# A change to a kernel

A Trainium2 kernel in raw Bass. Each change is traced through the code before it is run; then its result is given, and at the end why.

## The inputs

From the reference program:

~~~python
kernel_name = 'mk_adaln_d1_jaxref_r4_0bc225'
~~~

The reference program's inputs, by name, type and shape:

~~~text
L0_attn_x: float32 [8, 2048, 256]
L0_attn_w_qkv: float32 [256, 1536]
L0_attn_b_qkv: float32 [1536]
L0_attn_w_fc: float32 [512, 256]
L0_attn_b_fc: float32 [256]
L0_attn_gamma: float32 [256]
L0_attn_beta: float32 [256]
L0_ffn_W_r: float32 [256, 256]
L0_ffn_W_k: float32 [256, 256]
L0_ffn_W_v: float32 [256, 256]
L0_ffn_mu_r: float32 [256]
L0_ffn_mu_k: float32 [256]
L0_c: float32 [8, 256]
L0_wmod: float32 [256, 1536]
~~~

## The kernel

This version passes the check below. Parts that the changes do not touch are left out, as marked.

~~~python
from contextlib import ExitStack
import concourse.bass as bass
from concourse import mybir
F32 = mybir.dt.float32
F32R = mybir.dt.float32r
ALU = mybir.AluOpType
ACT = mybir.ActivationFunctionType
AX = mybir.AxisListType.X
P = 128
def adaln_block(nc, x, w_qkv, b_qkv, w_fc, b_fc, gamma, beta, w_r, w_k, w_v, mu_r, mu_k, c, wmod, out):
    B, L, D = x.shape
    HD = w_fc.shape[0]
    DX = 64
    H = HD // DX
    KD = D // P
    NP = H // 2
    CT = 512
    CH = L // CT
    NT = CT // P
    LAST = D - 1
    QK = 2 * HD
    SM_SCALE = float(DX) ** -0.5
    EPS_LN, EPS_ATT = 1e-5, 1e-6
    assert (KD, NP, NT, CH) == (2, 4, 4, 4)
    x_v = x.rearrange("b (j t p) d -> b j p t d", p=P, t=NT)
    out_v = out.rearrange("b (j t p) d -> b j p t d", p=P, t=NT)
    with ExitStack() as ctx:
        def sb(name, shape):
            return ctx.enter_context(nc.sbuf_tensor(name, shape, F32))
        def part(name, shape):
            return ctx.enter_context(nc.sbuf_tensor(name, shape, F32R))
        def bank(name):
            return ctx.enter_context(nc.psum_tensor(name, [P, 512], F32))
        def sem(name):
            return ctx.enter_context(nc.semaphore(name))
        gram = bank("gram")
        tr = [bank(f"tr{h}") for h in range(KD)]
        att = [bank(f"att{q}") for q in range(2)]
        work = [bank(f"work{w}") for w in range(3)]
        def r_banks(alone):
            return (att[0], att[1]) if alone else (work[2], work[0])
        def k_banks(alone):
            return (gram, work[2]) if alone else (work[1], work[2])
        ident = sb("ident", [P, P])
        ident_c = sb("ident_c", [P, KD, D])
        last_c = sb("last_c", [P, D])
        neg_half, half, quarter, minus_one, eps_att = (
            sb(n, [P, NT]) for n in ("neg_half", "half", "quarter", "minus_one", "eps_att"))
        wqkv_sb = sb("wqkv_sb", [P, KD, 3 * HD])
        wqk_last = sb("wqk_last", [P, QK])
        bv_col = sb("bv_col", [P, NP])
        wfc_c = sb("wfc_c", [P, NP, D])
        w_rk_hi = part("w_rk_hi", [P, 2, KD, D])
        w_rk_lo = part("w_rk_lo", [P, 2, KD, D])
        w_v_t = sb("w_v_t", [P, KD, D])
        mu_col = sb("mu_col", [P, 2, KD])
        wv_t = sb("wv_t", [P, NP, D])
        th_c = sb("th_c", [P, KD * B])
        silu_u = sb("silu_u", [P, KD * B])
        silu = sb("silu", [P, KD * B])
        mod_col = sb("mod_col", [P, 8, B])
        vb_col = sb("vb_col", [P, NP, B])
        col8 = sb("col8", [B, 2])
        fc_mean = sb("fc_mean", [P, NP])
        scratch = nc.dram_tensor("row_scratch", [B, 5 * D + QK], F32)
# ... lines 66 to 82 left out
        attn = sb("attn", [P, NP, P])
        m_sb = sb("m_sb", [P, KD, D])
        x_in = sb("x_in", [P, CH, NT, D])
        xb = sb("xb", [P, CH, NT, D])
        z = sb("z", [P, 2, NT, D])
        z_t = sb("z_t", [P, CH, KD, CT])
        st_a = sb("st_a", [P, CH, NT, 6])
        ag_a = sb("ag_a", [P, CH, 8, NT])
# ... lines 91 to 93 left out
        t_buf = sb("t_buf", [P, NT, D])
        x2 = sb("x2", [P, CH, NT, D])
# ... lines 96 to 107 left out
        def y_buf(j, alone):
            return x_in[:, j] if alone else y[:, j % 2]
        def mixed(j, alone):
            return (z_t[:, 2 * j - CH], z_t[:, 2 * j - CH + 1]) if alone and j >= CH // 2 else (xr[:], xk)
# ... lines 112 to 114 left out
        NR = 5 * D + QK
        CB, CA, QB, GB = 0, D, 2 * D, 2 * D + QK
# ... lines 117 to 183 left out
        xb_ready = sem("xb_ready")
# ... lines 185 to 188 left out
        t_done = sem("t_done")
        x2_ready = sem("x2_ready")
# ... lines 191 to 196 left out
        h2_ready = sem("h2_ready")
# ... lines 198 to 212 left out
        ro_ready = sem("ro_ready")
        y_ready = sem("y_ready")
        y_stored = [sem(f"y_stored{s}") for s in range(2)]
        def wait_past(eng, semaphore, count):
            if not isinstance(count, int) or count > 0:
                eng.wait_ge(semaphore, count)
        block = ctx.enter_context(nc.Block())
        @block.sync
        def _(sp):
            def load_x(b, j):
                sp.dma_start(x_in[:, j], x_v[b, j]).then_inc(x_loaded[j], 16)
            def load_ca(b):
                src = scratch[b, CA:CA + D].partition_broadcast(P)
                sp.dma_start(rows[:, 3], src).then_inc(ca_loaded, 16)
                sp.dma_start(wqk_aug[P - 1:P, KD - 1, :], scratch[b, QB:QB + QK].unsqueeze(0)).then_inc(edge_loaded, 16)
                sp.dma_start(res[P - 1:P, KD - 1, :], scratch[b, CB:CB + D].unsqueeze(0)).then_inc(edge_loaded, 16)
            def load_gates(b):
                src = scratch[b, GB:GB + 2 * D].partition_broadcast(P)
                sp.dma_start(rows[:, 0:2].rearrange("p r d -> p (r d)"), src).then_inc(gates_loaded, 16)
            def load_gb(b):
                src = scratch[b, GB + 2 * D:NR].partition_broadcast(P)
                sp.dma_start(rows[:, 2], src).then_inc(gb_loaded, 16)
            def next_x(b, j):
                sp.wait_ge(z_ready, CH * (b - 1) + j + 1)
                sp.wait_ge(xb_ready, CH * (b - 1) + j + 1)
                load_x(b, j)
            def next_ca(b):
                sp.wait_ge(m_ready, b)
                sp.wait_ge(wv_ready, b)
                load_ca(b)
            def next_gates(b):
                sp.wait_ge(xb_ready, CH * b)
                sp.wait_ge(now_step, 3 * b - 2)
                load_gates(b)
            def next_gb(b):
                sp.wait_ge(now_ready, b)
                load_gb(b)
            def store_y(b, j, alone=False):
                sp.wait_ge(y_ready, CH * b + j + 1)
                sp.dma_start(out_v[b, j], y_buf(j, alone)).then_inc(y_stored[j % 2], 16)
            def row_steps(b, first):
# ... lines 254 to 301 left out
        def _(pool):
# ... lines 303 to 336 left out
            def rstd_a(b, j):
                layernorm_factors(CH * b + j, st_a[:, j], ag_a[:, j], st_a_done, ag_a_step, rs_a_ready, EPS_LN)
            def rstd_2(b, j):
                i, ag = CH * b + j, ag_2[:, j % 2]
                layernorm_factors(i, st_2[:, j % 2], ag, st_2_done, ag_2_step, rs_2_step, EPS_LN)
                nc.gpsimd.tensor_tensor(ag[:, 0], ag[:, 3], minus_one[:], ALU.mult).then_inc(rs_2_step, 1)
                pool.wait_ge(rs_2_step, 2 * i + 2)
                nc.gpsimd.tensor_tensor(ag[:, 1], ag[:, 0], ag[:, 7], ALU.mult).then_inc(rs_2_ready, 1)
            def rstd_o(b, j):
                i, s = CH * b + j, j % 2
                pool.wait_ge(ssq_ready, i + 1)
                nc.gpsimd.tensor_tensor(ve_o[:, s], ssq[:, s], eps_att[:], ALU.add).then_inc(ve_o_done, 1)
                pool.wait_ge(ve_o_done, i + 1)
                nc.gpsimd.tensor_tensor(rs_o[:, s], ve_o[:, s], neg_half[:], ALU.pow).then_inc(rs_o_ready, 1)
            def make_xb(b, j, first=False):
                pool.wait_ge(x_loaded[j], 16 * (b + 1))
                pool.wait_ge(gates_loaded, 16 * (b + 1))
                if not first:
                    pool.wait_ge(x2_ready, CH * (b - 1) + j + 1)
                nc.gpsimd.tensor_tensor(xb[:, j], x_in[:, j], rows[:, 1].unsqueeze(1).to_broadcast([P, NT, D]),
                                        ALU.add).then_inc(xb_ready, 1)
            def prep_wv(b):
                pool.wait_ge(ca_loaded, 16 * (b + 1))
                wait_past(pool, m_ready, b)
                nc.gpsimd.tensor_tensor(wv_aug[:], wv_t[:], rows[:, 3].unsqueeze(1).to_broadcast([P, NP, D]),
                                        ALU.mult).then_inc(wv_step, 1)
                pool.wait_ge(wv_step, 2 * b + 1)
                nc.gpsimd.tensor_tensor(wv_aug[:, :, 0:LAST], wv_aug[:, :, 0:LAST],
                                        wv_aug[:, :, LAST:D].to_broadcast([P, NP, LAST]), ALU.subtract).then_inc(wv_step, 1)
                pool.wait_ge(wv_step, 2 * b + 2)
                nc.gpsimd.tensor_copy(wv_aug[:, :, LAST], vb_col[:, :, b]).then_inc(wv_ready, 1)
            def low_xk(b, j, alone=False):
                i = CH * b + j
                pool.wait_ge(xk_hi_ready, i + 1)
                nc.gpsimd.tensor_tensor(xk_lo[:], mixed(j, alone)[1], xk_hi[:].bitcast(F32), ALU.subtract).then_inc(xk_lo_ready, 1)
            def add_y(b, j, alone=False):
                i, y_j = CH * b + j, y_buf(j, alone)
                pool.wait_ge(ro_ready, 2 * i + 2)
                nc.gpsimd.tensor_tensor(y_j, y_j, x2[:, j], ALU.add).then_inc(y_ready, 1)
            def row_steps(b, first, far):
                n = b + 1
                rstd_o(b, 0)
                if not first:
                    low_xk(b - 1, 3)
                    add_y(b - 1, 2)
                rstd_2(b, 0)
                if first:
                    rstd_o(b, 1)
                    rstd_a(n, 2)
                    rstd_2(b, 1)
                    low_xk(b, 0)
                    rstd_o(b, 2)
                    rstd_a(n, 3)
                    make_xb(n, 0)
                else:
                    prep_wv(n)
                    rstd_o(b, 1)
                    make_xb(n, 0)
                    rstd_2(b, 1)
                    make_xb(n, 1)
                    low_xk(b, 0)
                    rstd_o(b, 2)
                    add_y(b - 1, 3)
                rstd_2(b, 2)
                if first:
                    make_xb(n, 1)
                make_xb(n, 2)
                rstd_o(b, 3)
                low_xk(b, 1)
                if first:
                    prep_wv(n)
                rstd_2(b, 3)
                make_xb(n, 3)
                add_y(b, 0)
                if far:
                    rstd_a(n + 1, 0)
                low_xk(b, 2)
                if far:
                    rstd_a(n + 1, 1)
                add_y(b, 1)
                if far:
                    rstd_a(n + 1, 2)
                    rstd_a(n + 1, 3)
            def last_row(b):
                rstd_o(b, 0)
                low_xk(b - 1, 3)
                add_y(b - 1, 2)
                rstd_2(b, 0)
                rstd_o(b, 1)
                rstd_o(b, 2)
                rstd_2(b, 1)
                add_y(b - 1, 3)
                rstd_o(b, 3)
                low_xk(b, 0)
                rstd_2(b, 2)
                low_xk(b, 1)
                rstd_2(b, 3)
                low_xk(b, 2, alone=True)
                add_y(b, 0)
                low_xk(b, 3, alone=True)
                for j in range(1, CH):
                    add_y(b, j, alone=True)
            build_constants()
            for j in range(CH):
                rstd_a(0, j)
            pool.wait_ge(w_copied, 2)
            pool.wait_ge(vb_ready, 1)
            prep_wv(0)
            for j in range(CH):
                make_xb(0, j, first=True)
            rstd_a(1, 0)
            rstd_a(1, 1)
            row_steps(0, True, True)
            with pool.Fori(1, B - 2) as b:
                row_steps(b, False, True)
            row_steps(B - 2, False, False)
            last_row(B - 1)
        @block.scalar
        def _(act):
            def load_weights():
                act.dma_start(bqk8, b_qkv[0:QK].partition_broadcast(B)).then_inc(bias_loaded, 16)
                act.dma_start(bfc8, b_fc.partition_broadcast(B)).then_inc(bias_loaded, 16)
# ... lines 459 to 468 left out
            def tanh_c():
                act.wait_ge(c_turned, 1)
                nc.scalar.activation(th_c[:], work[0][:, 0:KD * B], ACT.Tanh, scale=0.5).then_inc(c_tanh, 1)
            def copy_weights(first, dsts):
                for n, (dst, src) in enumerate(dsts):
                    act.wait_ge(w_turned, first + n + 1)
                    nc.scalar.activation(dst.rearrange("p a d -> p (a d)"), src[:], ACT.Copy).then_inc(w_copied, 1)
            def copy_z_t(b, j):
                i = CH * b + j
                for h in range(KD):
                    act.wait_ge(z_turned, 2 * i + h + 1)
                    nc.scalar.activation(z_t[:, j, h], tr[h][:], ACT.Copy).then_inc(z_t_ready, 1)
            def copy_gram(b):
                act.wait_ge(z_used, CH * (b + 1))
                nc.scalar.activation(g_sb[:, 0], gram[:, 0:D], ACT.Copy)
                nc.scalar.activation(g_sb[:, 1, P:D], gram[:, D:D + P], ACT.Copy).then_inc(g_up_ready, 1)
            def copy_gram_low(b):
                act.wait_ge(gram_turned, b + 1)
                nc.scalar.activation(g_sb[:, 1, 0:P], gram[:, D + P:2 * D], ACT.Copy).then_inc(g_ready, 1)
            def copy_gq(b):
                for m in range(KD):
                    act.wait_ge(gq_done, 2 * b + m + 1)
                    nc.scalar.activation(gq[:, m], att[m][:], ACT.Copy).then_inc(gq_ready, 1)
            def exps(b):
                act.wait_ge(s_dif_ready, b + 1)
                nc.scalar.activation(s_exp[:], s_dif[:], ACT.Exp, scale=SM_SCALE).then_inc(exp_done, 1)
            def copy_pv(b):
                for g in range(2):
                    act.wait_ge(pv_done, 2 * b + g + 1)
                    nc.scalar.activation(pv_t[:, 2 * g:2 * g + 2].rearrange("p n d -> p (n d)"), att[g][:],
                                         ACT.Copy).then_inc(pv_ready, 1)
            def squares(b, j):
                i, s = CH * b + j, j % 2
                if j == CH - 1:
                    wait_past(act, y_ready, CH * b)
                for t in range(NT):
                    if t % 2 == 0:
                        act.wait_ge(att_done, 2 * i + t // 2 + 1)
                    sq = nc.scalar.activation(x2[:, j, t], att[t // 2][:, (t % 2) * D:(t % 2 + 1) * D], ACT.Square,
                                              scale=float(D) ** -0.5, accum_out=ssq[:, s, t:t + 1])
                sq.then_inc(ssq_ready, 1)
            def copy_h2(b, j):
                i = CH * b + j
                for h in range(KD):
                    act.wait_ge(z2_turned, 2 * i + h + 1)
                    nc.scalar.activation(h2t[:, h, 1 + j * CT:1 + (j + 1) * CT], tr[h][:], ACT.Identity,
                                         bias=mod_now[:, h:h + 1], scale=mod_now[:, 2 + h:3 + h]).then_inc(h2_ready, 1)
            def split_xr(b, j, alone=False):
                i = CH * b + j
                wait_past(act, r_done, 2 * i)
                act.wait_ge(xr_mixed, i + 1)
                nc.scalar.activation(xr_hi[:], mixed(j, alone)[0], ACT.Copy).then_inc(xr_hi_ready, 1)
            def split_xk(b, j, alone=False):
                i = CH * b + j
                wait_past(act, k_done, 2 * i)
                act.wait_ge(xk_mixed, i + 1)
                nc.scalar.activation(xk_hi[:], mixed(j, alone)[1], ACT.Copy).then_inc(xk_hi_ready, 1)
            def take_r(b, j, alone=False):
                i, y_j = CH * b + j, y_buf(j, alone)
                if not alone:
                    wait_past(act, y_stored[j % 2], 16 * (2 * b + j // 2))
                for q in range(2):
                    act.wait_ge(r_done, 2 * i + q + 1)
                    nc.scalar.activation(y_j[:, 2 * q:2 * q + 2].rearrange("p t d -> p (t d)"), r_banks(alone)[q][:],
                                         ACT.Tanh, scale=0.5).then_inc(th_ready, 1)
            def take_k(b, j, alone=False, halves=(0, 1)):
                i = CH * b + j
                for h in halves:
                    k = k_banks(alone)[h]
                    act.wait_ge(k_done, 2 * i + h + 1)
                    nc.scalar.activation(k[:], k[:], ACT.Relu).then_inc(k_pos_ready, 1)
                    act.wait_ge(k_pos_ready, 2 * i + h + 1)
                    nc.scalar.activation(k[:], k[:], ACT.Square).then_inc(k_sq_ready, 1)
                    act.wait_ge(k_sq_ready, 2 * i + h + 1)
                    nc.scalar.activation(k_hi[:, h], k[:], ACT.Copy).then_inc(k_hi_ready, 1)
            def prep_base_qk(b):
                act.wait_ge(prep_step, 2 * b + 2)
                for k in range(KD):
                    n = P if k < KD - 1 else P - 1
                    nc.scalar.activation(wqk_aug[0:n, k], wqk_last[0:n], ACT.Copy, scale=neg_d[0:n])
                    ins = nc.scalar.activation(res[0:n, k], ident_c[0:n, k], ACT.Copy, scale=d_now[0:n, k:k + 1])
                ins.then_inc(prep_base, 1)
            def make_z2(b, j):
                i, s = CH * b + j, j % 2
                act.wait_ge(rs_2_ready, i + 1)
                for t in range(NT):
                    ins = nc.scalar.activation(z2[:, t], x2[:, j, t], ACT.Identity, bias=ag_2[:, s, 1, t:t + 1],
                                               scale=ag_2[:, s, 7, t:t + 1])
                ins.then_inc(z2_ready, 1)
            def row_steps(b, first):
                n = b + 1
                squares(b, 0)
                copy_z_t(n, 0)
                prep_base_qk(n)
                if first:
                    squares(b, 1)
                    copy_z_t(n, 1)
                    make_z2(b, 0)
                else:
                    take_r(b - 1, 3)
                    take_k(b - 1, 3)
                    make_z2(b, 0)
                    squares(b, 1)
                    copy_z_t(n, 1)
                copy_h2(b, 0)
                split_xr(b, 0)
                split_xk(b, 0)
                squares(b, 2)
                copy_z_t(n, 2)
                take_r(b, 0)
                make_z2(b, 1)
                take_k(b, 0)
                copy_h2(b, 1)
                squares(b, 3)
                make_z2(b, 2)
                split_xr(b, 1)
                split_xk(b, 1)
                copy_z_t(n, 3)
                copy_gram(n)
                copy_gram_low(n)
                copy_h2(b, 2)
                take_r(b, 1)
                take_k(b, 1)
                copy_gq(n)
                split_xr(b, 2)
                split_xk(b, 2)
                make_z2(b, 3)
                exps(n)
                take_r(b, 2)
                take_k(b, 2, halves=(0,))
                copy_pv(n)
                take_k(b, 2, halves=(1,))
                copy_h2(b, 3)
                split_xr(b, 3)
                split_xk(b, 3)
            def last_row(b):
                squares(b, 0)
                take_r(b - 1, 3)
                take_k(b - 1, 3)
                squares(b, 1)
                make_z2(b, 0)
                squares(b, 2)
                copy_h2(b, 0)
                make_z2(b, 1)
                split_xr(b, 0)
                squares(b, 3)
                split_xk(b, 0)
                copy_h2(b, 1)
                make_z2(b, 2)
                take_r(b, 0)
                take_k(b, 0, halves=(0,))
                split_xr(b, 1)
                take_k(b, 0, halves=(1,))
                split_xk(b, 1)
                copy_h2(b, 2)
                make_z2(b, 3)
                take_r(b, 1, alone=True)
                split_xr(b, 2, alone=True)
                take_k(b, 1, alone=True, halves=(0,))
                split_xk(b, 2, alone=True)
                take_k(b, 1, alone=True, halves=(1,))
                copy_h2(b, 3)
                take_r(b, 2, alone=True)
                split_xr(b, 3, alone=True)
                take_k(b, 2, alone=True, halves=(0,))
                split_xk(b, 3, alone=True)
                take_k(b, 2, alone=True, halves=(1,))
                take_r(b, 3, alone=True)
                take_k(b, 3, alone=True)
            load_weights()
            tanh_c()
# ... lines 640 to 643 left out
            copy_z_t(0, 2)
            copy_weights(0, [(wv_t[:, 0:2], att[0]), (wv_t[:, 2:4], att[1])])
            copy_z_t(0, 3)
            copy_gram(0)
# ... lines 648 to 653 left out
            with act.Fori(1, B - 1) as b:
                row_steps(b, False)
            last_row(B - 1)
        @block.vector
        def _(dve):
            def make_silu():
                dve.wait_ge(c_tanh, 1)
                nc.vector.scalar_tensor_tensor(silu_u[:], th_c[:], 1.0, work[0][:, 0:KD * B], ALU.add,
                                               ALU.mult).then_inc(row8_step, 1)
                dve.wait_ge(row8_step, 1)
                nc.vector.tensor_scalar(silu[:], silu_u[:], 0.5, None, ALU.mult).then_inc(silu_ready, 1)
            def take_mod_col(half, done):
                dve.wait_ge(done, 1)
                flat = mod_col[:].rearrange("p m b -> p (m b)")
                w = KD * B
                for m, add in ((2 * half, 0.0), (2 * half + 1, 1.0)):
                    ins = nc.vector.tensor_scalar(flat[:, m * w:(m + 1) * w], att[0][:, m * w:(m + 1) * w], add, None, ALU.add)
                ins.then_inc(mod_col_ready, 1)
            def rows_a():
# ... lines 673 to 677 left out
                dve.wait_ge(row8_a_read, 1)
                nc.vector.tensor_scalar(col8[:, 1:2], col8[:, 0:1], 1.0 / D, None, ALU.mult).then_inc(row8_step, 1)
                dve.wait_ge(row8_step, 2)
                nc.vector.tensor_scalar(centred, centred, col8[:, 1:2], None,
                                        ALU.subtract).then_inc(row8_step, 1)
            def rows_bias():
                dve.wait_ge(bias_done, 1)
                for g in range(2):
                    ins = nc.vector.tensor_tensor(row8[:, QB + g * HD:QB + (g + 1) * HD], work[1 + g][0:B, :],
                                                  bqk8[:, g * HD:(g + 1) * HD], ALU.add)
                ins.then_inc(row8_a_ready, 1)
                dve.wait_ge(small_loaded, 16 * 6)
                for p in range(NP):
                    ins = nc.vector.tensor_scalar(vb_col[:, p], att[1][:, p * B:(p + 1) * B], bv_col[:, p:p + 1], None, ALU.add)
                ins.then_inc(vb_ready, 1)
            def rows_b():
                steps = 3
                for n in range(2):
                    src, size, sign = work[0][0:B, n * D:(n + 1) * D], tmp8[:, 2 * n], tmp8[:, 2 * n + 1]
                    nc.vector.tensor_scalar(sign, src, -1.0, None, ALU.mult).then_inc(row8_step, 1)
                    dve.wait_ge(row8_step, steps + 1)
                    nc.vector.tensor_tensor(size, sign, src, ALU.max).then_inc(row8_step, 1)
                    dve.wait_ge(row8_step, steps + 2)
                    nc.vector.tensor_scalar(sign, src, 0.0, 2.0, ALU.is_ge, ALU.mult).then_inc(row8_step, 1)
                    nc.vector.tensor_scalar(size, size, 0.25, None, ALU.max).then_inc(row8_step, 1)
                    dve.wait_ge(row8_step, steps + 4)
                    nc.vector.scalar_tensor_tensor(size, sign, -1.0, size, ALU.add, ALU.mult).then_inc(row8_step, 1)
# ... lines 705 to 707 left out
                nc.vector.tensor_tensor(row8[:, GB + D:GB + 2 * D], tmp8[:, 0], beta8, ALU.mult)
                nc.vector.tensor_scalar(row8[:, GB + 2 * D:NR], tmp8[:, 2], 0.5, None, ALU.mult).then_inc(row8_b_ready, 1)
            def centre_fc():
                dve.wait_ge(wfc_loaded, 16)
                nc.vector.tensor_reduce(fc_mean[:], wfc_c[:], AX, ALU.add).then_inc(fc_step, 1)
                dve.wait_ge(fc_step, 1)
                nc.vector.tensor_scalar(fc_mean[:], fc_mean[:], 1.0 / D, None, ALU.mult).then_inc(fc_step, 1)
                dve.wait_ge(fc_step, 2)
                for p in range(NP):
                    ins = nc.vector.tensor_scalar(wfc_c[:, p], wfc_c[:, p], fc_mean[:, p:p + 1], None, ALU.subtract)
                ins.then_inc(fc_ready, 1)
            def stats_a(b, j):
                i = CH * b + j
                dve.wait_ge(x_loaded[j], 16 * (b + 1))
                for t in range(NT):
                    ins = nc.vector.bn_stats(st_a[:, j, t], x_in[:, j, t])
                ins.then_inc(st_a_done, 1)
            def make_z(b, j, first=False):
                i = CH * b + j
                dve.wait_ge(rs_a_ready, i + 1)
                if not (first and j < 2):
                    dve.wait_ge(z_used, i - 1)
                for t in range(NT):
                    ins = nc.vector.tensor_scalar(z[:, j % 2, t, 0:LAST], x_in[:, j, t, 0:LAST], ag_a[:, j, 3, t:t + 1],
                                                  ag_a[:, j, 7, t:t + 1], ALU.subtract, ALU.mult)
                ins.then_inc(z_ready, 1)
            def make_x2(b, j, mixes=None):
                i, s = CH * b + j, j % 2
                wait_past(dve, xk_mixed, CH * b + (max(j - 1, 0) if mixes is None else mixes))
                dve.wait_ge(rs_o_ready, i + 1)
                for t in range(NT):
                    ins = nc.vector.scalar_tensor_tensor(t_buf[:, t], att[t // 2][:, (t % 2) * D:(t % 2 + 1) * D],
                                                         rs_o[:, s, t:t + 1], g_row[:], ALU.mult, ALU.mult)
                ins.then_inc(t_done, 1)
                dve.wait_ge(t_done, i + 1)
                dve.wait_ge(xb_ready, i + 1)
                nc.vector.tensor_tensor(x2[:, j], t_buf[:], xb[:, j], ALU.add).then_inc(x2_ready, 1)
            def stats_2(b, j):
                i, s = CH * b + j, j % 2
                dve.wait_ge(x2_ready, i + 1)
                for t in range(NT):
                    ins = nc.vector.bn_stats(st_2[:, s, t], x2[:, j, t])
                ins.then_inc(st_2_done, 1)
            def mix(b, j, made=None, alone=False):
                i = CH * b + j
                if not alone:
                    wait_past(dve, xr_lo_ready, i)
                    wait_past(dve, xk_lo_ready, i)
                dve.wait_ge(x2_ready, CH * b + (min(j + 2, CH) if made is None else made))
                dve.wait_ge(h2_ready, 2 * i + 2)
                prev = h2t[:, :, j * CT:(j + 1) * CT]
                nc.vector.tensor_tensor(dif, h2t[:, :, 1 + j * CT:1 + (j + 1) * CT], prev, ALU.subtract).then_inc(dif_done, 1)
                dve.wait_ge(dif_done, i + 1)
                for n, (dst, ready) in enumerate(zip(mixed(j, alone), (xr_mixed, xk_mixed))):
                    for h in range(KD):
                        ins = nc.vector.scalar_tensor_tensor(dst[:, h], dif[:, h], mu_col[:, n, h:h + 1], prev[:, h],
                                                             ALU.mult, ALU.add)
                    ins.then_inc(ready, 1)
            def low_xr(b, j, alone=False):
                i = CH * b + j
                dve.wait_ge(xr_hi_ready, i + 1)
                nc.vector.tensor_tensor(xr_lo[:], mixed(j, alone)[0], xr_hi[:].bitcast(F32), ALU.subtract).then_inc(xr_lo_ready, 1)
            def low_k(b, j, alone=False):
                i = CH * b + j
                for h in range(KD):
                    dve.wait_ge(k_hi_ready, 2 * i + h + 1)
                    nc.vector.tensor_tensor(k_lo[:, h], k_banks(alone)[h][:], k_hi[:, h].bitcast(F32), ALU.subtract).then_inc(k_lo_ready, 1)
            def gate_o(b, j, alone=False):
                i, y_j = CH * b + j, y_buf(j, alone)
                dve.wait_ge(th_ready, 2 * i + 2)
                for q in range(2):
                    dve.wait_ge(o_done, 2 * i + q + 1)
                    half = y_j[:, 2 * q:2 * q + 2].rearrange("p t d -> p (t d)")
                    nc.vector.scalar_tensor_tensor(half, half, 1.0, work[q][:], ALU.add, ALU.mult).then_inc(ro_ready, 1)
            def take_g(b):
                dve.wait_ge(gates_loaded, 16 * (b + 1))
                nc.vector.tensor_copy(g_row[:], rows[:, 0])
                nc.vector.tensor_copy(mod_now[:], mod_col[:, 4:8, b]).then_inc(now_step, 1)
                dve.wait_ge(now_step, 3 * b + 1)
            def take_wvf(b, mixes=1):
                dve.wait_ge(x2_ready, CH * b + 2)
                wait_past(dve, xk_mixed, CH * b + mixes)
                dve.wait_ge(gb_loaded, 16 * (b + 1))
                nc.vector.tensor_tensor(wvf, w_v_t[:], rows[:, 2].unsqueeze(1).to_broadcast([P, KD, D]),
                                        ALU.mult).then_inc(now_step, 1)
                dve.wait_ge(now_step, 3 * b + 2)
                nc.vector.tensor_copy(wvf_hi[:], wvf).then_inc(now_step, 1)
                dve.wait_ge(now_step, 3 * b + 3)
                nc.vector.tensor_tensor(wvf_lo[:], wvf, wvf_hi[:].bitcast(F32), ALU.subtract).then_inc(now_ready, 1)
                dve.wait_ge(now_ready, b + 1)
            def prep_now(b):
                dve.wait_ge(ca_loaded, 16 * (b + 1))
                nc.vector.tensor_scalar(neg_d[:], rows[:, 3, LAST:D], -1.0, None, ALU.mult).then_inc(prep_step, 1)
                nc.vector.tensor_copy(d_now[:], mod_col[:, 2:4, b]).then_inc(prep_step, 1)
            def prep_qk(b):
                dve.wait_ge(prep_base, b + 1)
                for k in range(KD):
                    n = P if k < KD - 1 else P - 1
                    nc.vector.scalar_tensor_tensor(wqk_aug[0:n, k], wqkv_sb[0:n, k, 0:QK], d_now[0:n, k:k + 1],
                                                   wqk_aug[0:n, k], ALU.mult, ALU.add)
                    ins = nc.vector.scalar_tensor_tensor(res[0:n, k], last_c[0:n], neg_d[0:n], res[0:n, k],
                                                         ALU.mult, ALU.add)
                ins.then_inc(qk_ready, 1)
            def split_rk():
                for n in range(2):
                    dve.wait_ge(w_copied, n + 3)
                    ins = nc.vector.tensor_tensor(w_rk_lo[:, n].rearrange("p k d -> p (k d)"), work[n][:],
                                                  w_rk_hi[:, n].rearrange("p k d -> p (k d)").bitcast(F32), ALU.subtract)
                ins.then_inc(w_split, 1)
# ... lines 817 to 840 left out
            def make_m(b):
                dve.wait_ge(m_done, b + 1)
                dve.wait_ge(edge_loaded, 32 * (b + 1))
                nc.vector.tensor_tensor(m_sb[:].rearrange("p k d -> p (k d)"), gram[:],
                                        res[:].rearrange("p k d -> p (k d)"), ALU.add).then_inc(m_ready, 1)
            def row_steps(b, first, far):
# ... lines 847 to 851 left out
                if first:
# ... lines 853 to 856 left out
                    make_z(n, 2)
                else:
                    prep_qk(n)
                    low_k(b - 1, 3)
                    make_z(n, 2)
                    make_x2(b, 1)
                    stats_2(b, 1)
                mix(b, 0)
                low_xr(b, 0)
                if first:
                    prep_qk(n)
                else:
                    gate_o(b - 1, 3)
                take_wvf(b)
                make_x2(b, 2)
                stats_2(b, 2)
                low_k(b, 0)
                make_z(n, 3)
                mix(b, 1)
                low_xr(b, 1)
                gate_o(b, 0)
                make_x2(b, 3)
                stats_2(b, 3)
                mix(b, 2)
                low_k(b, 1)
                if far:
                    stats_a(n + 1, 0)
                low_xr(b, 2)
                gate_o(b, 1)
                softmax_dif(n)
                if far:
                    stats_a(n + 1, 1)
                softmax_norm(n)
                if far:
                    make_z(n + 1, 0)
                    make_z(n + 1, 1)
                    stats_a(n + 1, 2)
                    stats_a(n + 1, 3)
                low_k(b, 2)
                make_m(n)
                mix(b, 3)
                gate_o(b, 2)
                low_xr(b, 3)
            def last_row(b):
                take_g(b)
                make_x2(b, 0)
                stats_2(b, 0)
                low_k(b - 1, 3)
                make_x2(b, 1)
                stats_2(b, 1)
                gate_o(b - 1, 3)
                make_x2(b, 2, mixes=0)
                mix(b, 0, made=3)
                stats_2(b, 2)
                low_xr(b, 0)
                make_x2(b, 3, mixes=1)
                mix(b, 1, made=4)
                stats_2(b, 3)
                low_xr(b, 1)
                take_wvf(b, mixes=2)
                low_k(b, 0)
                mix(b, 2, alone=True)
                low_xr(b, 2, alone=True)
                gate_o(b, 0)
                low_k(b, 1, alone=True)
                mix(b, 3, alone=True)
                low_xr(b, 3, alone=True)
                gate_o(b, 1, alone=True)
                low_k(b, 2, alone=True)
                gate_o(b, 2, alone=True)
                low_k(b, 3, alone=True)
                gate_o(b, 3, alone=True)
            make_silu()
            stats_a(0, 0)
            stats_a(0, 1)
            take_mod_col(0, mod_a_done)
            rows_a()
            dve.wait_ge(const_ready, 10)
            make_z(0, 0, first=True)
# ... lines 936 to 958 left out
            with dve.Fori(1, B - 2) as b:
                row_steps(b, False, True)
            row_steps(B - 2, False, False)
            last_row(B - 1)
        @block.tensor
        def _(pe):
            mm = nc.tensor.matmul
            def mm3(dst, parts, start, stop):
                s_hi, s_lo, m_hi, m_lo = parts
                mm(dst, s_hi, m_lo, start=start, stop=False)
                mm(dst, s_hi, m_hi, start=False, stop=False)
                return mm(dst, s_lo, m_hi, start=False, stop=stop)
            def turn_c():
                pe.wait_ge(ident_ready, 1)
                pe.wait_ge(c_loaded, 16)
                for k in range(KD):
                    ins = nc.tensor.transpose(work[0][:, k * B:(k + 1) * B], c_sb[:, k * P:(k + 1) * P], ident[0:B, 0:B])
                ins.then_inc(c_turned, 1)
            def mod_columns(half):
                for n in range(4):
                    m = 6 * half + n
                    for k in range(KD):
                        ins = mm(att[0][:, (4 * half + n) * B:(4 * half + n + 1) * B], wmod_sb[:, k, m * P:(m + 1) * P],
                                 silu[:, k * B:(k + 1) * B], start=(k == 0), stop=(k == KD - 1))
                return ins
            def mod_a():
                pe.wait_ge(silu_ready, 1)
                pe.wait_ge(wmod_a_loaded, 16)
                for k in range(KD):
                    mm(work[0][0:B, :], silu[:, k * B:(k + 1) * B], wmod_sb[:, k, 0:2 * D], start=(k == 0), stop=(k == KD - 1))
                mod_columns(0).then_inc(mod_a_done, 1)
# ... lines 990 to 1001 left out
            def mod_b():
                pe.wait_ge(row8_a_read, 1)
                pe.wait_ge(wmod_b_loaded, 16)
                for n, m in enumerate((2, 5)):
                    for k in range(KD):
                        mm(work[0][0:B, n * D:(n + 1) * D], silu[:, k * B:(k + 1) * B], wmod_sb[:, k, m * D:(m + 1) * D],
                           start=(k == 0), stop=(k == KD - 1))
                mod_columns(1).then_inc(mod_b_done, 1)
            def turn_wv():
                pe.wait_ge(mod_col_ready, 2)
                pe.wait_ge(vb_ready, 1)
                for g in range(2):
                    for n in range(2):
                        p = 2 * g + n
                        for k in range(KD):
                            ins = nc.tensor.transpose(att[g][:, n * D + k * P:n * D + (k + 1) * P],
                                                      wqkv_sb[:, k, QK + p * P:QK + (p + 1) * P], ident[:])
                    ins.then_inc(w_turned, 1)
            def turn_ffn():
# ... lines 1021 to 1023 left out
                for n in range(3):
# ... lines 1025 to 1028 left out
                    ins.then_inc(w_turned, 1)
            def turn_and_gram(b, j, first=False):
                i = CH * b + j
                pe.wait_ge(z_ready, i + 1)
                if first or j == 1:
                    wait_past(pe, z_t_ready, 2 * i)
                elif j == 0:
                    wait_past(pe, h2_ready, 2 * CH * (b - 1))
                else:
                    pe.wait_ge(h2_ready, 2 * (CH * (b - 1) + j - 1))
                for h in range(KD):
                    for t in range(NT):
                        ins = nc.tensor.transpose(tr[h][:, t * P:(t + 1) * P], z[:, j % 2, t, h * P:(h + 1) * P], ident[:])
                    ins.then_inc(z_turned, 1)
                if j == 0 and not first:
                    pe.wait_ge(m_ready, b)
                for t in range(NT):
                    for k in range(KD):
                        ins = mm(gram[:, k * D:(k + 1) * D - k * P], z[:, j % 2, t, k * P:(k + 1) * P], z[:, j % 2, t, k * P:D],
                                 start=(j == 0 and t == 0 and k == 0), stop=(j == CH - 1 and t == NT - 1),
                                 skip_group_check=True)
                ins.then_inc(z_used, 1)
            def attention(b, j):
                i = CH * b + j
                pe.wait_ge(m_ready, b + 1)
                pe.wait_ge(z_t_ready, 2 * i + 2)
                wait_past(pe, t_done, i)
                for q in range(2):
                    for t in (2 * q, 2 * q + 1):
                        for k in range(KD):
                            ins = mm(att[q][:, (t % 2) * D:(t % 2 + 1) * D], z_t[:, j, k, t * P:(t + 1) * P], m_sb[:, k],
                                     start=(k == 0), stop=(k == KD - 1))
                    ins.then_inc(att_done, 1)
            def turn_z2(b, j, last=False):
                i = CH * b + j
                pe.wait_ge(z2_ready, i + 1)
                if not last and j < CH - 1:
                    pe.wait_ge(z_t_ready, 2 * (i + 1 + CH) + 2)
                else:
                    wait_past(pe, h2_ready, 2 * i)
                for h in range(KD):
                    for t in range(NT):
                        ins = nc.tensor.transpose(tr[h][:, t * P:(t + 1) * P], z2[:, t, h * P:(h + 1) * P], ident[:])
                    ins.then_inc(z2_turned, 1)
            def ffn_r(b, j, alone=False):
                i = CH * b + j
                pe.wait_ge(xr_lo_ready, i + 1)
                for q in range(2):
                    if alone:
                        pe.wait_ge(t_done, CH * (b + 1))
                    elif q == 1:
                        wait_past(pe, ro_ready, 2 * i - 1)
                    for t in (2 * q, 2 * q + 1):
                        tile = slice(t * P, (t + 1) * P)
                        for ch in range(KD):
                            ins = mm3(r_banks(alone)[q][:, (t % 2) * D:(t % 2 + 1) * D],
                                      (xr_hi[:, ch, tile], xr_lo[:, ch, tile], w_rk_hi[:, 0, ch], w_rk_lo[:, 0, ch]),
                                      start=(ch == 0), stop=(ch == KD - 1))
                    ins.then_inc(r_done, 1)
            def ffn_k(b, j, alone=False):
                i = CH * b + j
                pe.wait_ge(xk_lo_ready, i + 1)
                for dh in range(KD):
                    if dh == 0 and not alone:
                        wait_past(pe, ro_ready, 2 * i)
                    elif not alone:
                        pe.wait_ge(th_ready, 2 * i + 1)
                    rows_dh = slice(dh * P, (dh + 1) * P)
                    for ch in range(KD):
                        ins = mm3(k_banks(alone)[dh][:],
                                  (w_rk_hi[:, 1, ch, rows_dh], w_rk_lo[:, 1, ch, rows_dh], xk_hi[:, ch], xk_lo[:, ch]),
                                  start=(ch == 0), stop=(ch == KD - 1))
                    ins.then_inc(k_done, 1)
            def ffn_out(b, j, alone=False):
                i = CH * b + j
                pe.wait_ge(now_ready, b + 1)
                pe.wait_ge(k_lo_ready, 2 * i + 2)
                pe.wait_ge(th_ready, 2 * i + 2)
                if alone:
                    pe.wait_ge(ro_ready, 2 * i)
                for q in range(2):
                    for t in (2 * q, 2 * q + 1):
                        tile = slice(t * P, (t + 1) * P)
                        for ch in range(KD):
                            ins = mm3(work[q][:, (t % 2) * D:(t % 2 + 1) * D],
                                      (k_hi[:, ch, tile], k_lo[:, ch, tile], wvf_hi[:, ch], wvf_lo[:, ch]),
                                      start=(ch == 0), stop=(ch == KD - 1))
                    ins.then_inc(o_done, 1)
            def turn_gram(b):
                pe.wait_ge(g_up_ready, b + 1)
                nc.tensor.transpose(gram[:, D + P:2 * D], g_sb[:, 0, P:D], ident[:]).then_inc(gram_turned, 1)
            def gram_q(b):
                pe.wait_ge(g_ready, b + 1)
                pe.wait_ge(qk_ready, b + 1)
                pe.wait_ge(edge_loaded, 32 * (b + 1))
                wait_past(pe, t_done, CH * b)
                for m in range(KD):
                    for k in range(KD):
                        ins = mm(att[m][:], g_sb[:, k, m * P:(m + 1) * P], wqk_aug[:, k, 0:HD], start=(k == 0), stop=(k == KD - 1))
                    ins.then_inc(gq_done, 1)
            def scores(b):
                pe.wait_ge(gq_ready, 2 * b + 2)
                for p in range(NP):
                    for m in range(KD):
                        ins = mm(gram[:, p * P:(p + 1) * P], gq[:, m, p * P:(p + 1) * P], wqk_aug[:, m, HD + p * P:HD + (p + 1) * P],
                                 start=(m == 0), stop=(m == KD - 1))
                ins.then_inc(score_done, 1)
            def wv_attn(b):
                pe.wait_ge(attn_ready, b + 1)
                pe.wait_ge(wv_ready, b + 1)
                for p in range(NP):
                    ins = mm(att[p // 2][:, (p % 2) * D:(p % 2 + 1) * D], attn[:, p], wv_aug[:, p], start=True, stop=True)
                    if p % 2:
                        ins.then_inc(pv_done, 1)
            def make_m(b):
                pe.wait_ge(pv_ready, 2 * b + 2)
                for k in range(KD):
                    for p in range(NP):
                        ins = mm(gram[:, k * D:(k + 1) * D], pv_t[:, p, k * P:(k + 1) * P], wfc_c[:, p], start=(p == 0), stop=(p == NP - 1))
                ins.then_inc(m_done, 1)
            def row_steps(b, first):
                n = b + 1
                attention(b, 0)
                turn_and_gram(n, 0)
                if not first:
                    ffn_r(b - 1, 3)
                    ffn_k(b - 1, 3)
                attention(b, 1)
                if not first:
                    ffn_out(b - 1, 3)
                turn_and_gram(n, 1)
                turn_z2(b, 0)
                attention(b, 2)
                turn_and_gram(n, 2)
                ffn_r(b, 0)
                ffn_k(b, 0)
                turn_z2(b, 1)
                attention(b, 3)
                ffn_out(b, 0)
                turn_and_gram(n, 3)
                turn_z2(b, 2)
                turn_gram(n)
                ffn_r(b, 1)
                ffn_k(b, 1)
                gram_q(n)
                ffn_out(b, 1)
                scores(n)
                ffn_r(b, 2)
                ffn_k(b, 2)
                wv_attn(n)
                turn_z2(b, 3)
                make_m(n)
                ffn_out(b, 2)
            def last_row(b):
                attention(b, 0)
                ffn_r(b - 1, 3)
                ffn_k(b - 1, 3)
                attention(b, 1)
                ffn_out(b - 1, 3)
                attention(b, 2)
                turn_z2(b, 0, last=True)
                attention(b, 3)
                turn_z2(b, 1, last=True)
                ffn_r(b, 0)
                ffn_k(b, 0)
                turn_z2(b, 2, last=True)
                ffn_r(b, 1, alone=True)
                ffn_out(b, 0)
                ffn_k(b, 1, alone=True)
                turn_z2(b, 3, last=True)
                ffn_r(b, 2, alone=True)
                ffn_out(b, 1, alone=True)
                ffn_k(b, 2, alone=True)
                ffn_r(b, 3, alone=True)
                ffn_out(b, 2, alone=True)
                ffn_k(b, 3, alone=True)
                ffn_out(b, 3, alone=True)
            turn_c()
            mod_a()
            biases()
            turn_and_gram(0, 0, first=True)
            turn_and_gram(0, 1, first=True)
            mod_b()
# ... lines 1212 to 1225 left out
            with pe.Fori(1, B - 1) as b:
                row_steps(b, False)
            last_row(B - 1)
_INS = ['L0_attn_x', 'L0_attn_w_qkv', 'L0_attn_b_qkv', 'L0_attn_w_fc', 'L0_attn_b_fc', 'L0_attn_gamma', 'L0_attn_beta',
        'L0_ffn_W_r', 'L0_ffn_W_k', 'L0_ffn_W_v', 'L0_ffn_mu_r', 'L0_ffn_mu_k', 'L0_c', 'L0_wmod']
def kernel(**inputs):
# ... lines 1232 to 1237 left out
    for name in _INS:
        a = _np.ascontiguousarray(inputs[name])
        arrays[f"in_{name}_dram"] = a
        args.append(nc.dram_tensor(f"in_{name}_dram", a.shape, _mybir.dt.from_np(a.dtype), kind="ExternalInput").ap())
    shape = arrays["in_L0_attn_x_dram"].shape
    args.append(nc.dram_tensor("out_0_dram", shape, _mybir.dt.float32, kind="ExternalOutput").ap())
# ... lines 1244 to 1247 left out
~~~

## The check

Each version is built for the chip and then run in the instruction-level simulator with its race detector on. The run must end, and the outputs must be finite and agree with the reference within bounds. A version can fail by a data race, a semaphore race, a deadlock, NaN or inf, wrong values, a read of memory that it has not written, or a refusal by the build. The simulator fills memory that was never written with NaN and refuses most reads of bytes that still belong to an earlier tile.

## Change 1, to the kernel above

~~~diff
--- before.py
+++ after.py
@@ -41,6 +41,8 @@
             return (att[0], att[1]) if alone else (work[2], work[0])
         def k_banks(alone):
             return (gram, work[2]) if alone else (work[1], work[2])
+        def att_banks(j, alone):
+            return tr if alone and j == 1 else att
         ident = sb("ident", [P, P])
         ident_c = sb("ident_c", [P, KD, D])
         last_c = sb("last_c", [P, D])
@@ -420,15 +422,15 @@
             def last_row(b):
                 rstd_o(b, 0)
                 low_xk(b - 1, 3)
-                add_y(b - 1, 2)
+                rstd_o(b, 1)
                 rstd_2(b, 0)
-                rstd_o(b, 1)
                 rstd_o(b, 2)
                 rstd_2(b, 1)
-                add_y(b - 1, 3)
+                add_y(b - 1, 2)
                 rstd_o(b, 3)
                 low_xk(b, 0)
                 rstd_2(b, 2)
+                add_y(b - 1, 3)
                 low_xk(b, 1)
                 rstd_2(b, 3)
                 low_xk(b, 2, alone=True)
@@ -497,14 +499,16 @@
                     act.wait_ge(pv_done, 2 * b + g + 1)
                     nc.scalar.activation(pv_t[:, 2 * g:2 * g + 2].rearrange("p n d -> p (n d)"), att[g][:],
                                          ACT.Copy).then_inc(pv_ready, 1)
-            def squares(b, j):
+            def squares(b, j, alone=False):
                 i, s = CH * b + j, j % 2
                 if j == CH - 1:
                     wait_past(act, y_ready, CH * b)
+                elif alone:
+                    act.wait_ge(y_ready, CH * (b - 1) + j + 1)
                 for t in range(NT):
                     if t % 2 == 0:
                         act.wait_ge(att_done, 2 * i + t // 2 + 1)
-                    sq = nc.scalar.activation(x2[:, j, t], att[t // 2][:, (t % 2) * D:(t % 2 + 1) * D], ACT.Square,
+                    sq = nc.scalar.activation(x2[:, j, t], att_banks(j, alone)[t // 2][:, (t % 2) * D:(t % 2 + 1) * D], ACT.Square,
                                               scale=float(D) ** -0.5, accum_out=ssq[:, s, t:t + 1])
                 sq.then_inc(ssq_ready, 1)
             def copy_h2(b, j):
@@ -603,9 +607,9 @@
                 split_xk(b, 3)
             def last_row(b):
                 squares(b, 0)
+                squares(b, 1, alone=True)
                 take_r(b - 1, 3)
                 take_k(b - 1, 3)
-                squares(b, 1)
                 make_z2(b, 0)
                 squares(b, 2)
                 copy_h2(b, 0)
@@ -614,8 +618,8 @@
                 squares(b, 3)
                 split_xk(b, 0)
                 copy_h2(b, 1)
+                take_r(b, 0)
                 make_z2(b, 2)
-                take_r(b, 0)
                 take_k(b, 0, halves=(0,))
                 split_xr(b, 1)
                 take_k(b, 0, halves=(1,))
@@ -731,12 +735,12 @@
                     ins = nc.vector.tensor_scalar(z[:, j % 2, t, 0:LAST], x_in[:, j, t, 0:LAST], ag_a[:, j, 3, t:t + 1],
                                                   ag_a[:, j, 7, t:t + 1], ALU.subtract, ALU.mult)
                 ins.then_inc(z_ready, 1)
-            def make_x2(b, j, mixes=None):
+            def make_x2(b, j, mixes=None, alone=False):
                 i, s = CH * b + j, j % 2
                 wait_past(dve, xk_mixed, CH * b + (max(j - 1, 0) if mixes is None else mixes))
                 dve.wait_ge(rs_o_ready, i + 1)
                 for t in range(NT):
-                    ins = nc.vector.scalar_tensor_tensor(t_buf[:, t], att[t // 2][:, (t % 2) * D:(t % 2 + 1) * D],
+                    ins = nc.vector.scalar_tensor_tensor(t_buf[:, t], att_banks(j, alone)[t // 2][:, (t % 2) * D:(t % 2 + 1) * D],
                                                          rs_o[:, s, t:t + 1], g_row[:], ALU.mult, ALU.mult)
                 ins.then_inc(t_done, 1)
                 dve.wait_ge(t_done, i + 1)
@@ -901,17 +905,17 @@
                 take_g(b)
                 make_x2(b, 0)
                 stats_2(b, 0)
+                make_x2(b, 1, mixes=0, alone=True)
+                stats_2(b, 1)
                 low_k(b - 1, 3)
-                make_x2(b, 1)
-                stats_2(b, 1)
+                make_x2(b, 2, mixes=0)
                 gate_o(b - 1, 3)
-                make_x2(b, 2, mixes=0)
                 mix(b, 0, made=3)
+                low_xr(b, 0)
                 stats_2(b, 2)
-                low_xr(b, 0)
                 make_x2(b, 3, mixes=1)
+                stats_2(b, 3)
                 mix(b, 1, made=4)
-                stats_2(b, 3)
                 low_xr(b, 1)
                 take_wvf(b, mixes=2)
                 low_k(b, 0)
@@ -1048,21 +1052,28 @@
                                  start=(j == 0 and t == 0 and k == 0), stop=(j == CH - 1 and t == NT - 1),
                                  skip_group_check=True)
                 ins.then_inc(z_used, 1)
-            def attention(b, j):
+            def attention(b, j, alone=False):
                 i = CH * b + j
                 pe.wait_ge(m_ready, b + 1)
                 pe.wait_ge(z_t_ready, 2 * i + 2)
-                wait_past(pe, t_done, i)
+                if not alone:
+                    wait_past(pe, t_done, i)
+                elif j == 1:
+                    pe.wait_ge(h2_ready, 2 * CH * b)
+                else:
+                    pe.wait_ge(t_done, i - (j == 2))
                 for q in range(2):
                     for t in (2 * q, 2 * q + 1):
                         for k in range(KD):
-                            ins = mm(att[q][:, (t % 2) * D:(t % 2 + 1) * D], z_t[:, j, k, t * P:(t + 1) * P], m_sb[:, k],
+                            ins = mm(att_banks(j, alone)[q][:, (t % 2) * D:(t % 2 + 1) * D], z_t[:, j, k, t * P:(t + 1) * P], m_sb[:, k],
                                      start=(k == 0), stop=(k == KD - 1))
                     ins.then_inc(att_done, 1)
             def turn_z2(b, j, last=False):
                 i = CH * b + j
                 pe.wait_ge(z2_ready, i + 1)
-                if not last and j < CH - 1:
+                if last and j == 0:
+                    pe.wait_ge(t_done, CH * b + 2)
+                elif not last and j < CH - 1:
                     pe.wait_ge(z_t_ready, 2 * (i + 1 + CH) + 2)
                 else:
                     wait_past(pe, h2_ready, 2 * i)
@@ -1181,13 +1192,13 @@
                 ffn_out(b, 2)
             def last_row(b):
                 attention(b, 0)
+                attention(b, 1, alone=True)
                 ffn_r(b - 1, 3)
                 ffn_k(b - 1, 3)
-                attention(b, 1)
+                attention(b, 2, alone=True)
                 ffn_out(b - 1, 3)
-                attention(b, 2)
                 turn_z2(b, 0, last=True)
-                attention(b, 3)
+                attention(b, 3, alone=True)
                 turn_z2(b, 1, last=True)
                 ffn_r(b, 0)
                 ffn_k(b, 0)
~~~

### Trace

**Step 1, the diff in order.**
- New `att_banks(j, alone)`: `tr` when alone and j == 1, otherwise `att`.
- Pool `last_row`: `rstd_o(b, 1)` moves up. `add_y(b-1, 2)` moves after `rstd_2(b, 1)`, and `add_y(b-1, 3)` after `rstd_2(b, 2)`.
- `squares`: gains `alone`, reads `att_banks`, and for j != 3 with alone waits on `y_ready`.
- ACT `last_row`: `squares(b, 1, alone=True)` comes before `take_r(b-1, 3)`; `take_r(b, 0)` comes before `make_z2(b, 2)`.
- `make_x2`: gains `alone` and the bank choice.
- DVE `last_row`: x2(b,1) and its stats come before `low_k(b-1, 3)`, x2(b,2) before `gate_o(b-1, 3)`, and stats and low_xr are swapped.
- `attention`: alone waits on `h2_ready` (j = 1) or `t_done`.
- `turn_z2`: last with j = 0 waits on `t_done`.
- PE `last_row`: attention 1 comes before `ffn_r(b-1, 3)`, and attention 2 before `ffn_out(b-1, 3)`.

Take CH = 4 and b = B-1. Counts are written relative to 4b.

**Step 2, can attention(b,1) overwrite live `tr`?** It waits `h2_ready >= 8b`, so `copy_h2(b-1, 3)` has read both banks. The z transposes of row b were copied out under `z_t_ready >= 2i + 2`. The operands `z_t` and `m_sb` are the same as before. The output pieces are [P, 256] fp32, two per 2 KiB bank, each group closed before the next opens. This closes.

**Step 3, the readers of `tr`.** `squares(b, 1, alone=True)` waits for `att_done` 2(4b+1)+1 and then +2, which attention 1 raises. `make_x2(b, 1, ..., alone=True)` waits for `rs_o_ready >= 4b+2`. That count follows `ssq_ready >= 4b+2`, hence both halves of squares. `turn_z2(b, 0, last=True)` then waits `t_done >= 4b+2`, which is the read of `tr` by x2(b,1). ACT, DVE and PE therefore do not meet in these banks. The dropped wait for 8b was already met by PE in attention 1. This closes.

**Step 4, `att` for attention 2 and 3.** Attention 2 waits `t_done >= 4b+2-1 = 4b+1`, so x2(b,0) has read `att`, and squares 0 came before that. Attention 3 waits `t_done >= 4b+3`, so x2(b,2) has read it. This closes.

**Step 5, `squares(b, 1)` as a writer of x2[:, 1].** The previous reader is `add_y(b-1, 1)`. The new wait is `y_ready >= 4(b-1)+2`, exactly its increment. It sits at the end of the previous Pool row, with nothing of row b in front. This closes without a hang.

**Step 6, `squares(b, 2)` as a writer of x2[:, 2].** The previous reader is `add_y(b-1, 2)`:
`nc.gpsimd.tensor_tensor(y_j, y_j, x2[:, j], ALU.add)`.
Before the change it preceded `rstd_2(b, 0)` on Pool, and ACT ran `make_z2(b, 0)`, which waits on `rs_2_ready`, before `squares(b, 2)`. What orders the pair now? ACT calls `squares(b, 2)` without alone, so it has no wait on `y_ready`. Pool's new order is rstd_o 0, low_xk(b-1,3), rstd_o 1, rstd_2 0, rstd_o 2, rstd_2 1, add_y(b-1,2). `rstd_o(b, 2)` waits for `ssq_ready >= 4b+3`, raised only by `squares(b, 2)`. So the squares of row b are written before `add_y(b-1, 2)` reads the old row. That order is certain and the value is lost.

**Step 7, the next write of the same bytes.** `make_x2(b, 2, mixes=0)` on DVE ends with `nc.vector.tensor_tensor(x2[:, j], t_buf[:], xb[:, j], ALU.add)`. Its waits are `xk_mixed >= 4b`, `rs_o_ready >= 4b+3`, `t_done >= 4b+3` and `xb_ready >= 4b+3`. The count of `rs_o_ready` comes from `rstd_o(b, 2)`, which Pool issues before `add_y(b-1, 2)`. In the other direction, `add_y(b-1, 2)` waits only for `ro_ready` of the previous row, and `rstd_2(b, 1)` before it waits for stats_2(b,1), which DVE finishes before x2(b,2). Neither edge orders DVE's write of x2[:, 2] against Pool's read. The write follows four PSUM reads on DVE, while the read follows the small rstd_2 operations on Pool, so they also fall close in time. This is an unordered write and read in SBUF.

**Step 8, can both accesses run?** DVE needs attention 2, which needs `ffn_r/k(b-1, 3)`. Those depend on the low parts of the previous row, and `low_xk(b-1, 3)` is still second on Pool. ACT passes take_r and take_k(b-1,3), then `make_z2(b, 0)` after rstd_2 0, then squares 2. `low_k(b-1, 3)` gets its k_hi. Both accesses are reached.

**Step 9, `add_y(b-1, 3)` and squares 3.** `squares(b, 3)` takes the branch `j == CH - 1` and waits `y_ready >= 4b`. The 4b-th increment is `add_y(b-1, 3)`. Pool now puts it after `rstd_o(b, 3)`, which waits `ssq_ready >= 4b+4`, raised by `squares(b, 3)` itself. `y_ready` stands at 4b-1 and `ssq_ready` at 4b+3. ACT and Pool wait on each other for ever. This is a certain deadlock, reached after `add_y(b-1, 2)`, since that instruction precedes `rstd_o(b, 3)` on Pool.

**Step 10, remaining moves.** `take_r(b, 0)` before `make_z2(b, 2)` needs `r_done` from `ffn_r(b, 0)`, which PE issues without needing z2(b,2). `mix(b, 0, made=3)` still follows x2(b,2). The stats swaps keep `st_2` slots in order through earlier completed rstd_2 steps. The left-out part of `layernorm_factors` adds Pool work before the read, with the wait for the stats that step 7 counts.

**Step 11, weighing.** Besides the ordered overwrite of step 6, two faults stand in the last row. The unordered pair on x2[:, 2] (Pool `add_y(b-1, 2)` against DVE `make_x2(b, 2)`) exists on every schedule and runs before the run stalls. The cycle between `squares(b, 3)` and `rstd_o(b, 3)` is equally certain but comes later. With the race detector on, the data race is forecast to be reported first; a hang would be the result if it were not.

Verdict before the run: it fails with a data race (chance of passing: 2 in 100).

### Result

The version failed with a data race.

~~~text
RaceCondition: Single-core race (core 0)
READ(x2) without proper synchronization with prior op WRITE(x2) which is DVE instruction #1003, but this READ is only synchronized with DVE instructions through #996.
Prior Instruction I-2783 : DVE TensorTensor wait:S[xb_ready]>=31 out=[dt.float32@x2_set+2048:[[4096, 128], [1, 1024]]] in=[dt.float32@t_buf_set:[[1024, 128], [1, 1024]], dt.float32@xb_set+2048:[[4096, 128], [1, 1024]]] op=AluOpType.add  update:S[x2_ready]++1
Current Instruction I-1103 :  PL TensorTensor wait:S[ro_ready]>=54 out=[dt.float32@y_set:[[2048, 128], [1, 1024]]] in=[dt.float32@y_set:[[2048, 128], [1, 1024]], dt.float32@x2_set+2048:[[4096, 128], [1, 1024]]] op=AluOpType.add  update:S[y_ready]++1
~~~

## Trying a fix

Steps 6 and 7 found this pair: at b = 7, xb_ready>=31 marks the write of `make_x2(b, 2)`, ro_ready>=54 the read of `add_y(b - 1, 2)`. The read must precede `rstd_2(b, 0)`. Step 9 requires `add_y(b - 1, 3)` before `rstd_o(b, 3)`.

~~~diff
--- before.py
+++ after.py
@@ -424,12 +424,12 @@
                 low_xk(b - 1, 3)
                 rstd_o(b, 1)
+                add_y(b - 1, 2)
                 rstd_2(b, 0)
                 rstd_o(b, 2)
                 rstd_2(b, 1)
-                add_y(b - 1, 2)
+                add_y(b - 1, 3)
                 rstd_o(b, 3)
                 low_xk(b, 0)
                 rstd_2(b, 2)
-                add_y(b - 1, 3)
                 low_xk(b, 1)
                 rstd_2(b, 3)
~~~

The `rs_2_ready` wait in `make_z2(b, 0)` again orders the old read of x2[:, 2] before `squares(b, 2)`, and `rs_o_ready` then orders the DVE write. `squares(b, 3)` gets its `y_ready` count before Pool waits for it. The early `rstd_o(b, 1)` remains. Its inputs need neither moved add, so no cycle appears. The remaining risk is an overlap of buffers in left-out lines, exposed by the DVE and PE moves. Chance of passing: 88 in 100.

The patched version passed the check.

The pass confirms that the moved reads leave no reported race, that the values agree and that the run ends; it tests neither move alone, and the patched version was not run on a chip. The patch cures the faults on x2[:, 2] and the cycle, but gives up the delay of the Pool adds past `rstd_2(b, 1)` and `rstd_2(b, 2)`; only `rstd_o(b, 1)` still comes ahead of `add_y(b - 1, 2)`. "The read must precede `rstd_2(b, 0)`" is too strict: `squares(b, 2, alone=True)`, with `add_y(b - 1, 2)` between `rstd_2(b, 0)` and `rstd_o(b, 2)`, would also order it.

## Why change 1 failed

Engines are ordered by semaphores alone, as the Trainium skill (architecture page) states. Before the change, `make_z2(b, 0)` stood before `squares(b, 2)` on ACT and waited for work that Pool issued after the old read; `rs_o_ready` came later still and held DVE. Change 1 put the read behind `rstd_o(b, 2)`, whose `rs_o_ready` count lets DVE write, so nothing ordered that write against the read: this is the reported race. The ordered overwrite by the squares is no race but certain loss of chunk 2 of the old row. By the code a chip would lose the values too (not run).

The trace in hindsight. The forecast before the first run was right. Step 7 decided it, and step 6 rightly found the ordered overwrite.
Step 2 is false in "copied out under `z_t_ready >= 2i + 2`": for j = 1 that is 8b + 4, which covers only chunks 0 and 1 of row b, while all four need 8b + 8. What closes it is `h2_ready >= 8b`, since in the previous row ACT runs `copy_z_t(n, 3)` before `copy_h2(b, 3)`.
Step 5 is false in "with nothing of row b in front": the previous Pool row runs `prep_wv(n)` and all four `make_xb(n, j)`, which are work of row b, before that `add_y`. Its conclusion stands, since none of them waits for attention or squares of row b.
The cycle in step 9 recounts correctly, but no run showed it: the failing run stopped at the race, and the patched version no longer has it, because `add_y(b - 1, 3)` precedes `rstd_o(b, 3)`.

To carry over. When a last read of a buffer is moved later on one engine, check each next writer of those bytes for a wait that used to follow that read only through the old issue order, and check that no wait now needs a step behind it.
